# A change to a kernel

A Trainium2 kernel in raw Bass. Each change is traced through the code before it is run; then its result is given, and at the end why.

## The inputs

From the reference program:

~~~python
kernel_name = 'mk_decoder_preln_d2_seqx_r4_66f58d'
~~~

The reference program's inputs, by name, type and shape:

~~~text
x: float32 [8, 512, 256]
ctx_1024: float32 [8, 512, 256]
mask_BxS2_bf1: bool [8, 512]
L0_attn_q_w: float32 [256, 256]
L0_attn_q_b: float32 [256]
L0_attn_k_w: float32 [256, 256]
L0_attn_k_b: float32 [256]
L0_attn_v_w: float32 [256, 256]
L0_attn_v_b: float32 [256]
L0_attn_pk_w: float32 [256, 256]
L0_attn_pk_b: float32 [256]
L0_attn_pv_w: float32 [256, 256]
L0_attn_pv_b: float32 [256]
L0_xattn_W_q: float32 [256, 256]
L0_xattn_W_kv: float32 [256, 512]
L0_xattn_W_c: float32 [256, 256]
L0_ffn_w_gate: float32 [1024, 256]
L0_ffn_w_up: float32 [1024, 256]
L0_ffn_w_down: float32 [256, 1024]
L1_attn_W_qkv: float32 [256, 3072]
L1_attn_W_out: float32 [1024, 256]
L1_xattn_Wq: float32 [256, 256]
L1_xattn_bq: float32 [256]
L1_xattn_Wk: float32 [256, 256]
L1_xattn_bk: float32 [256]
L1_xattn_Wv: float32 [256, 256]
L1_xattn_bv: float32 [256]
L1_xattn_Wo: float32 [256, 256]
L1_xattn_bo: float32 [256]
L1_ffn_router_W: float32 [256, 8]
L1_ffn_router_b: float32 [8]
L1_ffn_W1: float32 [8, 256, 1024]
L1_ffn_b1: float32 [8, 1024]
L1_ffn_W2: float32 [8, 1024, 256]
L1_ffn_b2: float32 [8, 256]
~~~

## The kernel

This version passes the check below. Parts that the changes do not touch are left out, as marked.

~~~python
from contextlib import ExitStack
import numpy as np
import concourse.bass as bass
from concourse import mybir
F32 = mybir.dt.float32
BF16 = mybir.dt.bfloat16
F32R = mybir.dt.float32r
I32 = mybir.dt.int32
U32 = mybir.dt.uint32
U8 = mybir.dt.uint8
ALU = mybir.AluOpType
ACT = mybir.ActivationFunctionType
AX = mybir.AxisListType
P = 128
B, T, C = 8, 512, 256
NT = T // P
KC = C // P
NX = B * NT
H = 16
EPS = 1e-5
MASKED = -1e9
NEG = -1e30
class Loop:
    def __init__(self, sem, per, before=0):
        self.sem, self.per, self.before = sem, per, before
    def credit(self, eng):
        if self.before:
            eng.wait_ge(self.sem, self.before)
        if self.per > self.before:
            eng.sem_inc(self.sem, self.per - self.before)
    def wait(self, eng, it, k):
        if it is not None:
            assert self.per + k > 0
            eng.wait_ge(self.sem, it * self.per + (self.per + k))
        elif k > 0:
            eng.wait_ge(self.sem, k)
class Space:
    def __init__(self, nc, ctx, name):
        self.nc, self.ctx, self.name, self.sems = nc, ctx, name, []
    def sb(self, name, shape, dt=F32):
        return self.ctx.enter_context(self.nc.sbuf_tensor(f"{self.name}_{name}", shape, dt))
    def ps(self, name, shape, dt=F32):
        return self.ctx.enter_context(self.nc.psum_tensor(f"{self.name}_{name}", shape, dt))
    def sem(self, name):
        self.sems.append(self.ctx.enter_context(self.nc.semaphore(f"{self.name}_{name}")))
        return self.sems[-1]
    def clear(self):
        with self.nc.Block() as block:
            @block.sync
# ... lines 50 to 94 stand in the diff
    PER_G = UNITS // GROUPS
    LEAD = 13
    QROWS, MROWS = 3 * D + 1, 3 * D + 3
    NQK = 4
    QK_ORDER = (1, 0, 3, 2)
    SLOTS, BANKS, PTS = 3, 2, 10
    ident = consts["ident"]
    scale = float(D) ** -0.5
# ... lines 103 to 158 left out
        return sorted((st for st in at if st[0] in kinds), key=when)
# ... lines 160 to 175 left out
    bank, emptied, holder, open_value = {}, {}, [None] * BANKS, None
    used, turn_of = [-1] * BANKS, 0
    for n, st in enumerate(pe_steps):
        if st[0] in ("max", "exact"):
# ... lines 180 to 187 left out
    slot, reused, seen = {}, {}, []
    for st in pe_steps:
        if st[0] in ("max", "exact"):
# ... lines 191 to 212 left out
    for st in pe_steps:
# ... lines 214 to 219 left out
    with ExitStack() as ctx:
        s = Space(nc, ctx, name)
        h_tok = x_mem[:, 0:NT, :]
        hT, cT = s.sb("hT", [P, KC, T]), s.sb("cT", [P, 2, KC, T])
# ... lines 224 to 226 left out
        parts = s.sb("parts", [P, NQK, 2, T], F32R)
        qs, ks = s.sb("qs", [P, PAIRS, T], F32R), s.sb("ks", [P, PAIRS, T], F32R)
        ones = s.sb("ones", [2, T], F32R)
        nmax = s.sb("nmax", [P, 2, 4, 2 * NT])
# ... lines 231 to 235 left out
        stats, mv, rstd, half, eps = s.sb("stats", [P, NT, 6]), s.sb("mv", [P, NT, 2]), s.sb("rstd", [P, NT]), s.sb("half", [P, NT]), s.sb("eps", [P, NT])
        minus, shift = s.sb("minus", [P, NT]), s.sb("shift", [P, NT])
# ... lines 238 to 240 left out
        W = s.ps("W", [P, BANKS, 512])
        s_load, s_set, s_pad, s_qmask, s_init = s.sem("load"), s.sem("set"), s.sem("pad"), s.sem("qmask"), s.sem("init")
# ... lines 243 to 246 left out
        s_full, s_act, s_dve = s.sem("full"), s.sem("by_act"), s.sem("by_dve")
        s_guarded, s_maxed, s_scored, s_exped, s_valued = (s.sem(n) for n in ("guarded", "maxed", "scored", "exped", "valued"))
        s_stat, s_root, s_htok, s_high, s_mhi, s_inv = (s.sem(n) for n in ("stat", "root", "htok", "high", "mhi", "inv"))
# ... lines 250 to 266 left out
        def stack_dmas(eng, g, which, r, parts_of, sem):
            qk = g // 2 * 2 + which
            stack = (qs, ks)[which]
            pair = slice(2 * g, 2 * g + 2)
# ... lines 271 to 644 left out
            def _(pe):
                pe_program(pe)
            @block.scalar
            def _(act):
                act_program(act)
            @block.vector
            def _(dve):
                dve_program(dve)
            @block.gpsimd
            def _(pool):
                pool_program(pool)
            @block.sync
            def _(sp):
                sp_program(sp)
        s.clear()
def window_attention(nc, name, x_mem, consts, wq_d, wk_d, wv_d, wo_d, ctx_d, rope, bias_d):
    D, R, PAIRS, GROUPS = 16, 2, H // 2, H // 4
# ... lines 662 to 666 left out
    NQK = 4
    QK_ORDER = (1, 0, 3, 2)
    SLOTS, BANKS, PTS = 2, 4, 8
    ident, ident_bf = consts["ident"], consts["ident_bf"]
    scale = float(D) ** -0.5
# ... lines 672 to 733 left out
        return sorted((st for st in at if st[0] in kinds), key=when)
# ... lines 735 to 751 left out
    bank, emptied, holder, open_value = {}, {}, [None] * BANKS, None
    used, turn_of = [-1] * BANKS, 0
    for n, st in enumerate(pe_steps):
        if st[0] in COVERS + ("max", "exact"):
# ... lines 756 to 763 left out
    slot, reused, seen = {}, {}, []
    for st in pe_steps:
        if st[0] in COVERS:
# ... lines 767 to 789 left out
    for st in pe_steps:
# ... lines 791 to 799 left out
        h_tok = x_mem[:, 0:NT, :]
        hT, cT = s.sb("hT", [P, KC, T]), s.sb("cT", [P, 2, KC, T])
# ... lines 802 to 804 left out
        parts = s.sb("parts", [P, NQK, 2, T], F32R)
        qs, ks = s.sb("qs", [P, PAIRS, T], F32R), s.sb("ks", [P, PAIRS, T], F32R)
        ones = s.sb("ones", [2, T], F32R)
        nmax = s.sb("nmax", [P, 2, 4, 2 * NT])
# ... lines 809 to 813 left out
        stats, mv, rstd, half, eps = s.sb("stats", [P, NT, 6]), s.sb("mv", [P, NT, 2]), s.sb("rstd", [P, NT]), s.sb("half", [P, NT]), s.sb("eps", [P, NT])
        minus, shift = s.sb("minus", [P, NT]), s.sb("shift", [P, NT])
        bqk, bqs = s.sb("bqk", [P, 3 * KC]), s.sb("bqs", [P, KC])
        bvs, bo = s.sb("bvs", [P, KC, P]), s.sb("bo", [P, C])
        band = s.sb("band", [P, 2, 4, 2 * P], BF16)
        band32 = PT[:, 0:2, :, :].rearrange("p h r (i c) -> p h (r i) c", i=2)
        S = s.ps("S", [P, SLOTS, R, 512])
        W = s.ps("W", [P, BANKS, 512])
        s_load, s_set, s_pad, s_ones, s_init = s.sem("load"), s.sem("set"), s.sem("pad"), s.sem("ones"), s.sem("init")
# ... lines 823 to 827 left out
        s_full, s_act, s_dve = s.sem("full"), s.sem("by_act"), s.sem("by_dve")
        s_guarded, s_maxed, s_scored, s_exped, s_valued = (s.sem(n) for n in ("guarded", "maxed", "scored", "exped", "valued"))
        s_stat, s_root, s_htok, s_high, s_mhi, s_inv = (s.sem(n) for n in ("stat", "root", "htok", "high", "mhi", "inv"))
# ... lines 831 to 1258 left out
            def _(pe):
                pe_program(pe)
            @block.scalar
            def _(act):
                act_program(act)
            @block.vector
            def _(dve):
                dve_program(dve)
            @block.gpsimd
            def _(pool):
                pool_program(pool)
            @block.sync
            def _(sp):
                sp_program(sp)
        s.clear()
def self_attention(nc, x_mem, consts, wq_d, wk_d, wv_d, wo_d):
    D = 64
# ... lines 1276 to 1278 left out
    ident = consts["ident"]
    scale = float(D) ** -0.5
    def plan(which):
        steps = []
# ... lines 1283 to 1322 left out
    def drained_by(kind):
        return "act" if kind in ("v", "mt") else "dve"
# ... lines 1325 to 1328 left out
    for kind in ("exact", "max", "av", "sum"):
        counted[kind] = lambda k, kind=kind: k == kind
    class Pass:
        def __init__(self, which, prev=None):
# ... lines 1333 to 1342 left out
    first, last = Pass("first", whole), Pass("last", whole)
    BANKS = 3
    with ExitStack() as ctx:
        s = Space(nc, ctx, "self1")
        h_tok = x_mem[:, 0:NT, :]
# ... lines 1348 to 1352 left out
        nmax = s.sb("nmax", [P, NT, P])
# ... lines 1354 to 1360 left out
        stats, mv, rstd, half, eps = s.sb("stats", [P, NT, 6]), s.sb("mv", [P, NT, 2]), s.sb("rstd", [P, NT]), s.sb("half", [P, NT]), s.sb("eps", [P, NT])
        minus, shift = s.sb("minus", [P, NT]), s.sb("shift", [P, NT])
# ... lines 1363 to 1365 left out
        W = s.ps("W", [P, BANKS, 512])
        s_load, s_set, s_cast, s_low = s.sem("load"), s.sem("set"), s.sem("cast"), s.sem("low")
# ... lines 1368 to 1371 left out
        ring_full = loop("ring_full", "ring")
        drained = {"act": loop("drained_act", "act"), "dve": loop("drained_dve", "dve")}
        split = loop("split", "split")
        scored, exped = loop("scored", "exact"), loop("exped", "exact")
# ... lines 1376 to 1379 left out
        normed, s_stat, rooted = Loop(s.sem("normed"), NT, NT), Loop(s.sem("stat"), 2 * NT, 2 * NT), Loop(s.sem("rooted"), 4, 4)
# ... lines 1381 to 1385 left out
            def _(sp):
                for t, d, sem in zip(raw, (wq_d, wk_d, wv_d), s_weight):
                    sp.dma_start(t, d.rearrange("(k p) n -> p k n", p=P)).then_inc(sem, 16)
                sp.dma_start(wo[:, :, :], wo_d.rearrange("(k p) n -> p k n", p=P)).then_inc(s_load, 16)
            @block.vector
            def _(dve):
                dve.memset(half[:, :], -0.5).then_inc(s_set, 1)
                dve.memset(eps[:, :], EPS).then_inc(s_set, 1)
                dve.memset(minus[:, :], -1.0).then_inc(s_set, 1)
                dve.memset(ones[:, :], 1.0).then_inc(s_set, 1)
                dve.memset(ones_r[:, :].bitcast(F32), 1.0).then_inc(s_set, 1)
                dve.memset(nmax[:, :, :], 0.0).then_inc(s_set, 1)
# ... lines 1398 to 1506 left out
        def scalar_steps(act, b, order):
            for st in order.steps:
# ... lines 1509 to 1516 left out
                if kind == "htok":
# ... lines 1518 to 1522 left out
                    for i in range(NT):
                        act.activation(h_tok[:, i, :], next_x(b, i), ACT.Identity, bias=shift[:, i:i + 1],
                                       scale=rstd[:, i:i + 1]).then_inc(normed.sem, 1)
# ... lines 1526 to 1545 left out
        def vector_steps(dve, b, order):
            n_max = 0
            done = drained["dve"].sem
            for st in order.steps:
# ... lines 1550 to 1584 left out
                elif kind == "out":
                    ring_full.wait(dve, b, order.nth["ring"][st])
                    xt = x_mem[:, bass.ds(b * NT + (NT + n), 1), :].rearrange("p a c -> p (a c)")
                    dve.tensor_tensor(xt, bank_of(order, st)[:, 0:C], xt, ALU.add).then_inc(done, 1)
        def gpsimd_steps(pool, b, order):
            for kind, n, rel in order.steps:
                if kind == "stat":
# ... lines 1592 to 1598 left out
                    pool.tensor_tensor(shift[:, :], shift[:, :], minus[:, :], ALU.mult).then_inc(rooted.sem, 1)
# ... lines 1600 to 1607 left out
        with nc.Block() as block:
            @block.tensor
            def _(pe):
                tensor_steps(pe, None, first)
                for counter in (ring_full, scored, guarded, valued):
                    counter.credit(pe)
                with pe.Fori(0, B - 1) as b:
                    tensor_steps(pe, b, whole)
                tensor_steps(pe, B - 1, last)
            @block.scalar
            def _(act):
                scalar_steps(act, None, first)
                for counter in (drained["act"], split, exped, lifted, normed):
                    counter.credit(act)
                with act.Fori(0, B - 1) as b:
                    scalar_steps(act, b, whole)
                scalar_steps(act, B - 1, last)
            @block.vector
            def _(dve):
                vector_steps(dve, None, first)
                for counter in (drained["dve"], s_stat, maxed, scaled):
                    counter.credit(dve)
                with dve.Fori(0, B - 1) as b:
                    vector_steps(dve, b, whole)
                vector_steps(dve, B - 1, last)
            @block.gpsimd
            def _(pool):
                gpsimd_steps(pool, None, first)
                for counter in (rooted, added):
                    counter.credit(pool)
                with pool.Fori(0, B - 1) as b:
                    gpsimd_steps(pool, b, whole)
# ... lines 1640 to 1663 stand in the diff
            last = max(m for m in range(len(self.before.steps)) if m % self.banks == n)
            self.before.wait_drained(pe, it, self.before.steps[last], -1)
        return self.bank(st)
    def wait_full(self, eng, it, st, iterations=0):
        self.full.wait(eng, it, self.place[st] + 1 + iterations * self.full.per)
    def wait_drained(self, eng, it, st, iterations=0):
        d = self.drained[self.engine(st)]
        d.wait(eng, it, self.nth[st] + iterations * d.per)
LOOKBACK, TOPK, PHRASE = 64, 16, 32
BAND = LOOKBACK + P
GONE = -3e38
def band_attention(nc, x_mem, consts, a):
    ident = consts["ident"]
    scale = float(C) ** -0.5
    def attending(h):
        two = (2 * h, 2 * h + 1)
# ... lines 1680 to 1706 stand in the diff
        pair, epair, nmax = s.sb("pair", [P, NT, 2]), s.sb("epair", [P, NT, 2]), s.sb("nmax", [P, NT])
        E = s.sb("E", [P, NT, BAND])
        Wt = s.sb("Wt", [P, NT, 2 * P])
        WT = s.sb("WT", [P, 2, 2 * P])
        sumb, total, rinv, wphr = s.sb("sumb", [P, NT]), s.sb("total", [P, NT]), s.sb("rinv", [P, NT]), s.sb("wphr", [P, NT])
        stats, mv, rstd = s.sb("stats", [P, NT, 6]), s.sb("mv", [P, NT, 2]), s.sb("rstd", [P, NT])
        half, eps = s.sb("half", [P, NT]), s.sb("eps", [P, NT])
# ... lines 1714 to 1755 stand in the diff
                    if n == 0:
                        ring.wait_drained(pe, b, ("norm", KC - 1), -1)
                    dst = ring.free_bank(pe, b, (kind, n))
                    for c in range(KC):
                        m = pe.matmul(dst, w3[:, c, n * P:(n + 1) * P], hT[:, c, :], start=(c == 0), stop=(c == KC - 1))
                    m.then_inc(ring.full.sem, 1)
                elif kind == "v":
# ... lines 1763 to 1765 left out
                    m.then_inc(ring.full.sem, 1)
                elif kind == "score":
                    if n == 0:
                        ring.wait_drained(pe, b, proj[-1])
                    ready.wait(pe, b, n + 1 - NT)
# ... lines 1771 to 1773 left out
                    m.then_inc(scored.sem, 1)
                elif kind == "norm":
                    dst = ring.free_bank(pe, b, (kind, n))
                    normed.wait(pe, b, NT)
                    for i in range(NT):
                        m = pe.transpose(dst[:, i * P:(i + 1) * P], h_tok[:, i, n * P:(n + 1) * P], ident)
                    m.then_inc(ring.full.sem, 1)
                elif kind == "flip":
                    dst = ring.free_bank(pe, b, (kind, n))
                    weighted.wait(pe, b, n + 1)
                    for k in range(0 if n else 1, 2):
                        m = pe.transpose(dst[:, k * P:(k + 1) * P], Wt[:, n, k * P:(k + 1) * P], ident)
                    m.then_inc(ring.full.sem, 1)
# ... lines 1787 to 1792 stand in the diff
                                  start=(k == first), stop=(k == 1))
                    for k in range(first, 2):
                        m = pe.matmul(dst[:, C:2 * C], phraseT[:, k, :], vv[:, n - 1 + k, C:2 * C],
                                      start=(k == first), stop=(k == 1))
                    m.then_inc(ring.full.sem, 1)
        def scalar_steps(act, b, order, ring):
            for st in order:
                kind, n = st
                if kind == "exp":
                    ready.wait(act, b, n + 1 - NT)
                    act.activation(E[:, n, :], Sm[:, n, :], ACT.Exp, bias=nmax[:, n:n + 1]).then_inc(exped.sem, 1)
                    act.activation(epair[:, n, :], pair[:, n, :], ACT.Exp, bias=nmax[:, n:n + 1]).then_inc(exped.sem, 1)
# ... lines 1805 to 1807 left out
                src, done = ring.bank(st), ring.drained["act"].sem
                if kind == "proj":
                    which, c = n // KC, n % KC
                    if which == 0:
                        act.activation(qT[:, c, :], src, ACT.Identity, bias=b3s[:, c:c + 1], scale=scale).then_inc(done, 1)
                    else:
                        act.activation(kk[:, c, which - 1, LOOKBACK:], src, ACT.Identity, bias=b3[:, n:n + 1]).then_inc(done, 1)
# ... lines 1815 to 1822 stand in the diff
                n_done[0] += 1
                ins.then_inc(stepped.sem, 1)
            def stepped_through(before_search=False):
# ... lines 1826 to 1833 stand in the diff
                    step(dve.tensor_tensor(Sm[:, i, :], S[:, i, 0:BAND], bias[:, 0 if i == 0 else 1, :], ALU.add))
                    for t, at in enumerate((shift, phrase)):
                        step(dve.tensor_tensor_reduce(junk[:, 2 * (i % 2) + t, :], S[:, i, t * BAND:(t + 1) * BAND], at[:, :], 1.0, 0.0,
                                                      ALU.mult, ALU.add, pair[:, i, t:t + 1]))
                stepped_through(True)
# ... lines 1839 to 1846 left out
                dve.sem_inc(ready.sem, len(two))
# ... lines 1848 to 1853 left out
            def weigh(two):
# ... lines 1855 to 1859 left out
                for i in two:
                    dve.scalar_tensor_tensor(out=Wt[:, i, P - LOOKBACK:], in0=shift[:, :], scalar=epair[:, i, 0:1], in1=E[:, i, :],
                                             op0=ALU.mult, op1=ALU.add).then_inc(weighted.sem, 1)
# ... lines 1863 to 1867 left out
                if two[0] == 0:
                    step(dve.tensor_scalar(rinv[:, 0:1], rinv[:, 0:1], after_first[:, :], None, ALU.mult))
                    stepped_through()
                for i in two:
                    step(dve.tensor_scalar(wphr[:, i:i + 1], epair[:, i, 1:2], rinv[:, i:i + 1], None, ALU.mult))
                stepped_through()
# ... lines 1874 to 1891 stand in the diff
                    weigh((2 * n, 2 * n + 1))
# ... lines 1893 to 1942 stand in the diff
FC = INNER // P
def ternary_ffn(nc, x_mem, consts, a):
    ident_bf = consts["ident_bf"]
    HALVES = 2
    order = []
# ... lines 1948 to 1954 left out
    ending = [("raise", NT - 1), ("turn_p", NT - 2), ("quant", NT - 1), ("down", NT - 2), ("turn_p", NT - 1), ("down", NT - 1)]
    ring_steps = [st for st in order if st[0] in ("turn_x", "turn_p", "down")]
    def drained_by(kind, n):
        return "dve" if kind == "down" else "act"
    with ExitStack() as ctx:
# ... lines 1960 to 1965 left out
        h_tok = s.sb("h_tok", [P, NT, C])
# ... lines 1967 to 1975 left out
        stats, mv, rstd = s.sb("stats", [P, NT, 6]), s.sb("mv", [P, NT, 2]), s.sb("rstd", [P, NT])
        half, eps = s.sb("half", [P, NT]), s.sb("eps", [P, NT])
        GU = s.ps("GU", [P, 2, 2, 512])
        W = s.ps("W", [P, 4, 512])
        s_load, s_set, s_fence = s.sem("load"), s.sem("set"), s.sem("fence")
        s_sum, s_tot, s_q = s.sem("sum"), s.sem("tot"), s.sem("q")
        ring = Ring(s, W, 4, ring_steps, drained_by)
# ... lines 1983 to 1989 left out
        s_stat = Loop(s.sem("stat"), 2 * NT)
        rooted = Loop(s.sem("rooted"), 2)
        stepped = Loop(s.sem("stepped"), 5 * NT + 5)
# ... lines 1993 to 2018 left out
        s_first, s_p1, s_p2, s_p3 = s.sem("first"), s.sem("first_root"), s.sem("first_q"), s.sem("first_turned")
        with nc.Block() as block:
            @block.sync
            def _(sp):
                for n in names:
                    k = KC if n != "down" else FC
                    sp.dma_start(w[n][:, :].rearrange("p (k n) -> p k n", k=k),
                                 a[f"L0_ffn_w_{n}T"].rearrange("(k p) n -> p k n", p=P)).then_inc(s_load, 16)
# ... lines 2027 to 2065 left out
            def _(pool):
                pool.wait_ge(s_set, 2)
                pool.wait_ge(s_first, 2 * NT)
                pool.tensor_tensor(rstd[:, :], mv[:, :, 1], eps[:, :], ALU.add).then_inc(s_p1, 1)
                pool.wait_ge(s_p1, 1)
                pool.tensor_tensor(rstd[:, :], rstd[:, :], half[:, :], ALU.pow).then_inc(s_p1, 1)
            @block.tensor
            def _(pe):
                pe.wait_ge(s_p2, 1)
                turn_x(pe, s_p3)
                pe.wait_ge(s_set, 4)
                pe.wait_ge(s_sum, 3)
                pe.matmul(W[:, 0, 0:3], ones[:, :], part[:, :], start=True, stop=True).then_inc(s_tot, 1)
            @block.scalar
            def _(act):
                act.wait_ge(s_p3, 1)
                act.copy(hqT[:, :, :].rearrange("p c t -> p (c t)"), W[:, ring.place[("turn_x", 0)] % 4, :].bitcast(BF16)).then_inc(s_p3, 1)
# ... lines 2083 to 2142 left out
            def next_tile(i):
                return x_mem[:, bass.ds(b * NT + (2 * NT + i), 1), :].rearrange("p a c -> p (a c)")
# ... lines 2145 to 2191 left out
            def _(pe):
                for sem in (ring.full, gated):
                    sem.credit(pe)
                with pe.Fori(0, B) as b:
                    tensor_steps(pe, b, order)
                tensor_steps(pe, B, ending)
            @block.scalar
            def _(act):
                for sem in (ring.drained["act"], silued, raised):
                    sem.credit(act)
                with act.Fori(0, B) as b:
                    scalar_steps(act, b, order)
                scalar_steps(act, B, ending)
            @block.vector
            def _(dve):
                for sem in (ring.drained["dve"], multiplied, scaled, quantised, x_quantised, s_stat, stepped, refreshed):
                    sem.credit(dve)
                with dve.Fori(0, B) as b:
                    vector_steps(dve, b, order)
                vector_steps(dve, B, ending)
            @block.gpsimd
            def _(pool):
                rooted.credit(pool)
                with pool.Fori(0, B) as b:
                    s_stat.wait(pool, b, 2 * NT)
                    pool.tensor_tensor(rstd[:, :], mv[:, :, 1], eps[:, :], ALU.add).then_inc(rooted.sem, 1)
                    rooted.wait(pool, b, 1)
                    pool.tensor_tensor(rstd[:, :], rstd[:, :], half[:, :], ALU.pow).then_inc(rooted.sem, 1)
# ... lines 2220 to 2237 left out
def route(nc, x_all, consts, a, sorted_rows, W2, b1T, b2B, owner, s_w, s_bias):
    ident = consts["ident"]
    E = EXPERTS
# ... lines 2241 to 2246 left out
        hT = s.sb("hT", [P, 2, C])
# ... lines 2248 to 2253 left out
        cnt, tiles, start, end = s.sb("cnt", [P, E]), s.sb("tiles", [P, E]), s.sb("start", [P, 2, E]), s.sb("end", [P, E])
        over, own = s.sb("over", [P, SLOTS + AHEAD, E]), s.sb("own", [P, SLOTS + AHEAD])
        stats = consts["spare"][:, 3 * NX * E:3 * NX * E + NX * 6].rearrange("p (t s) -> p t s", s=6)
        mv, rstd = s.sb("mv", [P, NX, 2]), s.sb("rstd", [P, NX])
        half = s.sb("half", [P, NX])
        tr = s.ps("tr", [P, 2, 512])
# ... lines 2260 to 2262 left out
        s_load, s_set, s_stat, s_mv, s_root, s_h = (s.sem(n) for n in ("load", "set", "stat", "mv", "root", "h"))
        s_tr, s_hT, s_lg, s_lgd = (s.sem(n) for n in ("tr", "hT", "lg", "lgd"))
# ... lines 2265 to 2409 left out
def experts(nc, s, consts, a, sorted_rows, out, W2, b1T, b2B, owner, s_w, s_bias):
    DEEP = 3
    assert SLOTS % DEEP == 0 and AHEAD >= 2
    ident = consts["ident"]
# ... lines 2414 to 2422 left out
    s_turned, s_moved, s_first, s_act, s_dve, s_second, s_y = (s.sem(n) for n in ("turned", "moved", "first", "by_act", "by_dve", "second", "y"))
# ... lines 2424 to 2450 left out
        def _(sp):
            for n in range(DEEP):
                sp.dma_start(xs[:, n, :], tiles[n, :, 0:C]).then_inc(s_loaded[n], 16)
                load_w1(sp, n, expert_of(sp, n))
            for n in range(DEEP):
                sp.dma_start(rest[:, n, :], tiles[n, :, C:ROW]).then_inc(s_rest[n], 16)
        @block.tensor
        def _(pe):
            pe.wait_ge(s_loaded[0], 16)
            turn(pe, 0)
            pe.wait_ge(s_moved, 1)
            pe.wait_ge(s_w1[0], 16)
            first_product(pe, 0)
            pe.wait_ge(s_loaded[1], 16)
            turn(pe, 1)
# ... lines 2466 to 2476 left out
        def _(dve):
            e = expert_of(dve, 0)
            dve.wait_ge(s_bias, 32)
            dve.wait_ge(s_first, 1)
            relu_by_dve(dve, 0, e)
            dve.sem_inc(s_y, 1)
        @block.gpsimd
        def _(pool):
            pool.sem_inc(s_freed, DEEP)
    with nc.Block() as block:
# ... lines 2487 to 2504 left out
        def _(act):
            with act.Fori(0, SLOTS // DEEP) as t:
                for j in range(DEEP):
                    e_next = expert_of(act, t * DEEP + (j + 1))
                    act.wait_ge(s_first, t * DEEP + (j + 2))
                    relu_by_act(act, j + 1, e_next)
                    act.wait_ge(s_turned, t * DEEP + (j + 3))
                    copy_x(act)
# ... lines 2513 to 2527 left out
        def _(pool):
            for n in range(SLOTS):
                pool.wait_ge(s_y, n + 2)
                pool.indirect_dma_start(out=out, out_offset=bass.IndirectOffsetOnAxis(ap=rest[:, n % DEEP, TOKEN - C:TOKEN - C + 1].bitcast(I32), axis=0),
                                        in_=y[:, n % DEEP, :], in_offset=None, bounds_check=B * T - 1, oob_is_err=False).then_inc(s_stored, 16)
                pool.wait_ge(s_stored, 16 * (n + 1))
                pool.sem_inc(s_freed, 1)
# ... lines 2535 to 2551 left out
def build(nc, a, outs, phases=("band", "cross0", "ffn", "self", "cross1", "moe")):
    with ExitStack() as ctx:
        s = Space(nc, ctx, "all")
        x_mem = s.sb("x", [P, NT + NX + NT, C])
        x_all = x_mem[:, NT:, :]
        ident, ident_bf = s.sb("ident", [P, P]), s.sb("ident_bf", [P, P], BF16)
        s_x, s_c, s_id = s.sem("x"), s.sem("c"), s.sem("ident")
        consts = {"ident": ident[:, :], "ident_bf": ident_bf[:, :], "window_band": a["window_band"], "lows_d": a["lows"],
                  "x_loaded": s_x, "spare": x_mem[:, 0:NT, :].rearrange("p n c -> p (n c)")}
        with nc.Block() as block:
# ... lines 2562 to 2573 stand in the diff
                dve.memset(x_mem[:, NT + NX:, :], 0.0).then_inc(s_c, 1)
                dve.wait_ge(s_id, 16)
                dve.tensor_copy(ident_bf[:, :], ident[:, :]).then_inc(s_c, 1)
                dve.wait_ge(s_c, 3)
        if "band" in phases:
            band_attention(nc, x_mem, consts, a)
# ... lines 2580 to 2588 left out
                             a["ctx_T"], (a["cos1"], a["sin1"], a["turn1"]),
                             (a["L1_xattn_bqkv"], a["L1_xattn_bo"]))
        if "moe" in phases:
            mixture(nc, x_all, consts, a, outs)
        else:
            with nc.Block() as block:
# ... lines 2595 to 2601 stand in the diff
    d = np.arange(P) % 32 // 2
    w = f(1.0) / f(10000.0) ** (np.arange(1, D + 1, 2, dtype=f) / f(D))
    ang = np.arange(1, T + 1, dtype=f)[None, :] * w[(d // 2)][:, None]
    sign0 = np.where(d % 2 == 0, -1.0, 1.0)[:, None]
    cos0, sin0 = np.cos(ang).astype(f), (np.sin(ang) * sign0).astype(f)
    turn0 = np.zeros((P, P), f)
    turn0[np.arange(P) ^ 2, np.arange(P)] = 1
    half = D // 2
# ... lines 2610 to 2617 left out
def spread_order():
    D = C // H
# ... lines 2620 to 2649 left out
    c["slot_no"] = np.broadcast_to(np.arange(SLOTS + AHEAD, dtype=f), (P, SLOTS + AHEAD)).copy()
    return c
def laid_out(inputs):
    a = {k: np.asarray(v) for k, v in inputs.items()}
    m = shape_constants()
# ... lines 2655 to 2663 stand in the diff
    for n in ("gate", "up", "down"):
        m[f"L0_ffn_w_{n}T"] = a[f"L0_ffn_w_{n}"].T
    qkv = a["L1_attn_W_qkv"].reshape(C, -1, 3)
    for n, name in enumerate("qkv"):
        m[f"L1_attn_W_{name}"] = qkv[:, :, n]
    m["L1_attn_W_out"] = a["L1_attn_W_out"]
    for n in "qkvo":
        order = spread if n in "qk" else slice(None)
# ... lines 2672 to 2678 left out
def program(nc, arrays, phases=None):
# ... lines 2680 to 2690 left out
~~~

## The check

Each version is built for the chip and then run in the instruction-level simulator with its race detector on. The run must end, and the outputs must be finite and agree with the reference within bounds. A version can fail by a data race, a semaphore race, a deadlock, NaN or inf, wrong values, a read of memory that it has not written, or a refusal by the build. The simulator fills memory that was never written with NaN and refuses most reads of bytes that still belong to an earlier tile.

## Change 1, to the kernel above

~~~diff
--- before.py
+++ after.py
@@ -50,45 +50,6 @@
             def _(sp):
                 for sem in self.sems:
                     sp.sem_clear(sem)
-def first_norm(nc, name, x_all, ident, h_tok, hT, tr):
-    with ExitStack() as ctx:
-        s = Space(nc, ctx, name + "_first")
-        stats, mv, rstd = s.sb("stats", [P, NT, 6]), s.sb("mv", [P, NT, 2]), s.sb("rstd", [P, NT])
-        half = s.sb("half", [P, NT])
-        s_stats, s_mv, s_pool, s_h, s_tr, s_ev = (s.sem(n) for n in ("stats", "mv", "pool", "h", "tr", "ev"))
-        with nc.Block() as block:
-            @block.vector
-            def _(dve):
-                for i in range(NT):
-                    dve.bn_stats(stats[:, i, :], x_all[:, i, :]).then_inc(s_stats, 1)
-                dve.wait_ge(s_stats, NT)
-                for i in range(NT):
-                    dve.bn_aggr(mv[:, i, :], stats[:, i, :]).then_inc(s_mv, 1)
-                dve.wait_ge(s_tr, 2)
-                dve.tensor_copy(hT[:, 1, :], tr[:, 1, :]).then_inc(s_ev, 1)
-            @block.gpsimd
-            def _(pool):
-                pool.memset(half[:, :], -0.5).then_inc(s_pool, 1)
-                pool.wait_ge(s_mv, NT)
-                pool.tensor_scalar(rstd[:, :], mv[:, :, 1], EPS, None, ALU.add).then_inc(s_pool, 1)
-                pool.wait_ge(s_pool, 2)
-                pool.tensor_tensor(rstd[:, :], rstd[:, :], half[:, :], ALU.pow).then_inc(s_pool, 1)
-                pool.wait_ge(s_pool, 3)
-                for i in range(NT):
-                    pool.tensor_scalar(h_tok[:, i, :], x_all[:, i, :], mv[:, i, 0:1], rstd[:, i:i + 1],
-                                       ALU.subtract, ALU.mult).then_inc(s_h, 1)
-            @block.tensor
-            def _(pe):
-                pe.wait_ge(s_h, NT)
-                for c in range(KC):
-                    for i in range(NT):
-                        t = pe.transpose(tr[:, c, i * P:(i + 1) * P], h_tok[:, i, c * P:(c + 1) * P], ident)
-                    t.then_inc(s_tr, 1)
-            @block.scalar
-            def _(act):
-                act.wait_ge(s_tr, 1)
-                act.copy(hT[:, 0, :], tr[:, 0, :]).then_inc(s_ev, 1)
-        s.clear()
 def spread_attention(nc, name, x_mem, consts, wq_d, wk_d, wv_d, wo_d, ctx_d, rope, mask_d):
     D, R, PAIRS, GROUPS = 16, 2, H // 2, H // 4
     UNITS = PAIRS * NT
@@ -1640,24 +1601,34 @@
                 gpsimd_steps(pool, B - 1, last)
         s.clear()
 class Ring:
-    def __init__(self, s, tensor, banks, steps, drained_by, before=None):
+    def __init__(self, s, tensor, banks, steps, drained_by, before=None, start=(), banks_of=None):
         self.tensor, self.banks, self.steps = tensor, banks, steps
         self.before = before or self
         self.who = [drained_by(*st) for st in steps]
         self.place = {st: n for n, st in enumerate(steps)}
+        self.banks_of = banks_of
         self.engines = sorted(set(self.who))
         self.nth, seen = {}, {e: 0 for e in self.engines}
         for st, e in zip(steps, self.who):
             seen[e] += 1
             self.nth[st] = seen[e]
-        self.full = before.full if before else Loop(s.sem("ring_full"), len(steps))
-        self.drained = before.drained if before else {e: Loop(s.sem("drained_" + e), seen[e]) for e in self.engines}
+        started = {e: sum(drained_by(*st) == e for st in start) for e in self.engines}
+        shared = before or banks_of
+        self.full = shared.full if shared else Loop(s.sem("ring_full"), len(steps), len(start))
+        self.drained = shared.drained if shared else {e: Loop(s.sem("drained_" + e), seen[e], started[e]) for e in self.engines}
     def engine(self, st):
         return self.who[self.place[st]]
+    def bank_no(self, st):
+        return (self.banks_of or self).place[st] % self.banks
     def bank(self, st):
-        return self.tensor[:, self.place[st] % self.banks, :]
+        return self.tensor[:, self.bank_no(st), :]
     def free_bank(self, pe, it, st):
         n = self.place[st]
+        if self.banks_of:
+            users = [t for t in self.steps[:n] if self.bank_no(t) == self.bank_no(st)]
+            if users:
+                self.wait_drained(pe, it, users[-1])
+            return self.bank(st)
         if n >= self.banks:
             self.wait_drained(pe, it, self.steps[n - self.banks])
         else:
@@ -1680,27 +1651,30 @@
         return ([("exp", n) for n in two] + [("weigh", h)], [("flip", n) for n in two], [("out", n) for n in two])
     (weigh0, flip0, out0), (weigh1, flip1, out1) = attending(0), attending(1)
     proj = [("proj", n) for n in range(3 * KC)]
-    order = proj[:2] + weigh0 + [("stat", 0)] + proj[2:4] + flip0 + proj[4:5] + out0 + weigh1 + [("htok", 0)]
-    order += flip1 + proj[5:] + out1 + [("score", i) for i in range(NT)]
-    order += [("v", 0), ("choose", 0)] + [("v", i) for i in range(1, NT)] + [("choose", 1)]
-    order += [("norm", c) for c in range(KC)]
-    ending = weigh0 + flip0 + out0 + weigh1 + flip1 + out1
+    scores, values = [("score", i) for i in range(NT)], [("v", i) for i in range(NT)]
+    turned = [("norm", c) for c in range(KC)]
+    order = weigh0 + weigh1 + [("stat", 0)] + proj + flip0 + out0 + scores + [("choose", 0)] + values + [("choose", 1)]
+    order += turned + flip1 + out1
+    starting = [st for st in order if st[0] in ("stat", "proj", "score", "choose", "v", "norm")]
+    ending = weigh0 + weigh1 + flip0 + out0 + flip1 + out1
     def in_ring(steps):
         return [st for st in steps if st[0] in ("proj", "flip", "out", "v", "norm")]
     def drained_by(kind, n):
-        return "act" if kind in ("proj", "flip", "norm") else "dve"
+        return "dve" if kind == "out" else "act"
     with ExitStack() as ctx:
         s = Space(nc, ctx, "band")
         w3 = s.sb("w3", [P, KC, 3 * C])
         wvv = s.sb("wvv", [P, KC, 2 * C])
         b3, b3s, bvv = s.sb("b3", [P, 3 * KC]), s.sb("b3s", [P, KC]), s.sb("bvv", [P, 2 * C])
+        table = s.sb("table", [P, 4 * BAND + 2 * P + 1])
         h_tok, hT = s.sb("h_tok", [P, NT, C]), s.sb("hT", [P, KC, T])
         qT = s.sb("qT", [P, KC, T])
         kk = s.sb("kk", [P, KC, 2, LOOKBACK + T])
         vv = s.sb("vv", [P, NT, 2 * C])
-        bias, shift, phrase = s.sb("bias", [P, 2, BAND]), s.sb("shift", [P, BAND]), s.sb("phrase", [P, BAND])
-        phraseT = s.sb("phraseT", [P, 2, P])
-        after_first = s.sb("after_first", [P, 1])
+        bias = table[:, 0:2 * BAND].rearrange("p (n k) -> p n k", n=2)
+        shift, phrase = table[:, 2 * BAND:3 * BAND], table[:, 3 * BAND:4 * BAND]
+        phraseT = table[:, 4 * BAND:4 * BAND + 2 * P].rearrange("p (n k) -> p n k", n=2)
+        after_first = table[:, 4 * BAND + 2 * P:]
         junk = s.sb("junk", [P, 4, BAND])
         Sm, taken8, taken16 = s.sb("Sm", [P, NT, BAND]), s.sb("taken8", [P, 2, BAND]), s.sb("taken16", [P, NT, BAND])
         best8, next8 = s.sb("best8", [P, NT, 8]), s.sb("next8", [P, NT, 8])
@@ -1714,42 +1688,69 @@
         S = s.ps("S", [P, NT, 512])
         W = s.ps("W", [P, 4, 512])
         s_load, s_set, s_fence, s_b3s = s.sem("load"), s.sem("set"), s.sem("fence"), s.sem("b3s")
-        ring = Ring(s, W, 4, in_ring(order), drained_by)
+        s_stat0, s_root0, s_h0, s_turn0 = (s.sem(n) for n in ("stat0", "root0", "h0", "turn0"))
+        ring = Ring(s, W, 4, in_ring(order), drained_by, start=in_ring(starting))
+        first_ring = Ring(s, W, 4, in_ring(starting), drained_by, banks_of=ring)
         last_ring = Ring(s, W, 4, in_ring(ending), drained_by, ring)
-        scored = Loop(s.sem("scored"), NT)
-        ready = Loop(s.sem("ready"), NT)
+        scored = Loop(s.sem("scored"), NT, NT)
+        ready = Loop(s.sem("ready"), NT, NT)
         exped = Loop(s.sem("exped"), 2 * NT)
         weighted = Loop(s.sem("weighted"), NT)
-        s_stat = Loop(s.sem("stat"), 2 * NT)
-        rooted, normed = Loop(s.sem("rooted"), 2), Loop(s.sem("normed"), NT)
-        stepped = Loop(s.sem("stepped"), NT * 12 + NT // 2 + 1)
-        N_LOADS = 18
+        biased = Loop(s.sem("biased"), NT, NT)
+        s_stat = Loop(s.sem("stat"), 2 * NT, 2 * NT)
+        rooted, normed = Loop(s.sem("rooted"), 2, 2), Loop(s.sem("normed"), NT, NT)
+        CHOOSE = 16
+        stepped = Loop(s.sem("stepped"), NT * 12 + NT // 2 + 1, 2 * CHOOSE)
+        s_x = consts["x_loaded"]
+        N_LOADS = 5
         with nc.Block() as block:
             @block.sync
             def _(sp):
-                loads = [(w3[:, :, n * C:(n + 1) * C], a[f"L0_attn_{w}_wT"].rearrange("(k p) n -> p k n", p=P))
-                         for n, w in enumerate(("q", "k", "pk"))]
-                loads += [(wvv[:, :, n * C:(n + 1) * C], a[f"L0_attn_{w}_wT"].rearrange("(k p) n -> p k n", p=P))
-                          for n, w in enumerate(("v", "pv"))]
-                loads += [(b3[:, n * KC + c:n * KC + c + 1], a[f"L0_attn_{w}_b"][c * P:(c + 1) * P].unsqueeze(1))
-                          for n, w in enumerate(("q", "k", "pk")) for c in range(KC)]
-                loads += [(bvv[:, n * C:(n + 1) * C], a[f"L0_attn_{w}_b"].unsqueeze(0).partition_broadcast(P))
-                          for n, w in enumerate(("v", "pv"))]
-                loads += [(bias[:, :, :], a["band_bias"]), (shift[:, :], a["band_shift"]), (phrase[:, :], a["phrase"]),
-                          (phraseT[:, :, :], a["phrase_T"]), (after_first[:, :], a["after_first"])]
-                assert len(loads) == N_LOADS, len(loads)
-                for dst, src in loads:
+                for dst, src in ((w3[:, :, :], a["L0_attn_w3"].rearrange("(k p) n -> p k n", p=P)), (b3[:, :], a["L0_attn_b3"]),
+                                 (table[:, :], a["band_table"]), (wvv[:, :, :], a["L0_attn_wvv"].rearrange("(k p) n -> p k n", p=P)),
+                                 (bvv[:, :], a["L0_attn_bvv"].unsqueeze(0).partition_broadcast(P))):
                     sp.dma_start(dst, src).then_inc(s_load, 16)
+                for n in range(1, B):
+                    sp.dma_start(x_mem[:, NT + n * NT:NT + (n + 1) * NT, :],
+                                 a["x"][n * T:(n + 1) * T, :].rearrange("(n p) c -> p n c", p=P)).then_inc(s_x, 16)
             @block.vector
             def _(dve):
-                dve.memset(half[:, :], -0.5).then_inc(s_set, 1)
-                dve.memset(eps[:, :], EPS).then_inc(s_set, 1)
+                dve.wait_ge(s_x, 16)
+                for i in range(NT):
+                    dve.bn_stats(stats[:, i, :], x_mem[:, NT + i, :]).then_inc(s_stat0, 1)
+                dve.wait_ge(s_stat0, NT)
+                for i in range(NT):
+                    dve.bn_aggr(mv[:, i, :], stats[:, i, :]).then_inc(s_stat0, 1)
                 dve.memset(kk[:, :, :, 0:LOOKBACK], 0.0).then_inc(s_set, 1)
                 dve.memset(Wt[:, :, 0:P - LOOKBACK], 0.0).then_inc(s_set, 1)
-                for t in (Sm, taken16, pair, vv):
-                    dve.memset(t[:, :, :], 0.0).then_inc(s_set, 1)
-                dve.memset(nmax[:, :], 0.0).then_inc(s_set, 1)
-        first_norm(nc, "band", x_mem[:, NT:, :], ident, h_tok, hT, W)
+                dve.wait_ge(s_root0, 4)
+                for i in range(NT):
+                    dve.tensor_scalar(h_tok[:, i, :], x_mem[:, NT + i, :], mv[:, i, 0:1], rstd[:, i:i + 1],
+                                      ALU.subtract, ALU.mult).then_inc(s_h0, 1)
+                dve.wait_ge(s_turn0, 2)
+                dve.tensor_copy(hT[:, 1, :], W[:, 1, :]).then_inc(s_set, 1)
+            @block.gpsimd
+            def _(pool):
+                pool.memset(half[:, :], -0.5).then_inc(s_root0, 1)
+                pool.memset(eps[:, :], EPS).then_inc(s_root0, 1)
+                pool.wait_ge(s_root0, 2)
+                pool.wait_ge(s_stat0, 2 * NT)
+                pool.tensor_tensor(rstd[:, :], mv[:, :, 1], eps[:, :], ALU.add).then_inc(s_root0, 1)
+                pool.wait_ge(s_root0, 3)
+                pool.tensor_tensor(rstd[:, :], rstd[:, :], half[:, :], ALU.pow).then_inc(s_root0, 1)
+            @block.tensor
+            def _(pe):
+                pe.wait_ge(s_h0, NT)
+                for c in range(KC):
+                    for i in range(NT):
+                        m = pe.transpose(W[:, c, i * P:(i + 1) * P], h_tok[:, i, c * P:(c + 1) * P], ident)
+                    m.then_inc(s_turn0, 1)
+            @block.scalar
+            def _(act):
+                act.wait_ge(s_turn0, 1)
+                act.copy(hT[:, 0, :], W[:, 0, :]).then_inc(s_b3s, 1)
+                act.wait_ge(s_load, 16 * N_LOADS)
+                act.activation(b3s[:, :], b3[:, 0:KC], ACT.Identity, scale=scale).then_inc(s_b3s, 1)
         def tensor_steps(pe, b, order, ring):
             for kind, n in order:
                 if kind == "proj":
@@ -1787,6 +1788,7 @@
                 elif kind == "out":
                     dst = ring.free_bank(pe, b, (kind, n))
                     ring.wait_drained(pe, b, ("flip", n))
+                    biased.wait(pe, b, n + 1 - NT)
                     first = 0 if n else 1
                     for k in range(first, 2):
                         pe.matmul(dst[:, 0:C], WT[:, n % 2, k * P:(k + 1) * P], vv[:, n - 1 + k, 0:C],
@@ -1815,8 +1817,14 @@
                 elif kind == "flip":
                     first = 0 if n else P
                     act.copy(WT[:, n % 2, first:], src[:, first:2 * P]).then_inc(done, 1)
+                elif kind == "v":
+                    act.copy(vv[:, n, :], src).then_inc(done, 1)
                 elif kind == "norm":
                     act.copy(hT[:, n, :], src).then_inc(done, 1)
+        def tile_of(b, n, ahead):
+            if b is None:
+                return x_mem[:, (1 + ahead) * NT + n, :]
+            return x_mem[:, bass.ds(b * NT + ((2 + ahead) * NT + n), 1), :].rearrange("p a c -> p (a c)")
         def vector_steps(dve, b, order, ring):
             n_done = [0]
             def step(ins):
@@ -1826,8 +1834,6 @@
                 stepped.wait(dve, b, n_done[0])
                 if before_search:
                     dve.sem_inc(s_fence, 1)
-            def next_tile(i):
-                return x_mem[:, bass.ds(b * NT + (2 * NT + i), 1), :].rearrange("p a c -> p (a c)")
             def choose(two):
                 for i in two:
                     scored.wait(dve, b, i + 1)
@@ -1874,18 +1880,13 @@
             for st in order:
                 kind, n = st
                 if kind == "stat":
+                    normed.wait(dve, b, 0)
                     for i in range(NT):
-                        dve.bn_stats(stats[:, i, :], next_tile(i)).then_inc(s_stat.sem, 1)
+                        dve.bn_stats(stats[:, i, :], tile_of(b, i, 1)).then_inc(s_stat.sem, 1)
                     s_stat.wait(dve, b, NT)
                     dve.sem_inc(s_fence, 1)
                     for i in range(NT):
                         dve.bn_aggr(mv[:, i, :], stats[:, i, :]).then_inc(s_stat.sem, 1)
-                elif kind == "htok":
-                    rooted.wait(dve, b, 2)
-                    ring.wait_full(dve, b, ("norm", KC - 1), -1)
-                    for i in range(NT):
-                        dve.tensor_scalar(h_tok[:, i, :], next_tile(i), mv[:, i, 0:1], rstd[:, i:i + 1],
-                                          ALU.subtract, ALU.mult).then_inc(normed.sem, 1)
                 elif kind == "choose":
                     choose((2 * n, 2 * n + 1))
                 elif kind == "weigh":
@@ -1893,50 +1894,64 @@
                 elif kind == "out":
                     ring.wait_full(dve, b, st)
                     src, done = ring.bank(st), ring.drained["dve"].sem
-                    xt = x_mem[:, bass.ds(b * NT + n, 1), :].rearrange("p a c -> p (a c)")
+                    xt = tile_of(b, n, -1)
                     step(dve.scalar_tensor_tensor(out=xt, in0=src[:, 0:C], scalar=rinv[:, n:n + 1], in1=xt, op0=ALU.mult, op1=ALU.add))
                     stepped_through()
                     dve.scalar_tensor_tensor(out=xt, in0=src[:, C:2 * C], scalar=wphr[:, n:n + 1], in1=xt, op0=ALU.mult, op1=ALU.add).then_inc(done, 1)
+            assert order is ending or n_done[0] == (2 * CHOOSE if order is starting else stepped.per), n_done
+        def gpsimd_steps(pool, b, order, ring):
+            for kind, n in order:
+                if kind == "stat":
+                    s_stat.wait(pool, b, 2 * NT)
+                    normed.wait(pool, b, 0)
+                    pool.tensor_tensor(rstd[:, :], mv[:, :, 1], eps[:, :], ALU.add).then_inc(rooted.sem, 1)
+                    rooted.wait(pool, b, 1)
+                    pool.tensor_tensor(rstd[:, :], rstd[:, :], half[:, :], ALU.pow).then_inc(rooted.sem, 1)
+                    rooted.wait(pool, b, 2)
+                    ring.wait_full(pool, b, ("norm", KC - 1), -1)
+                    for i in range(NT):
+                        pool.tensor_scalar(h_tok[:, i, :], tile_of(b, i, 1), mv[:, i, 0:1], rstd[:, i:i + 1],
+                                           ALU.subtract, ALU.mult).then_inc(normed.sem, 1)
                 elif kind == "v":
-                    ring.wait_full(dve, b, st)
-                    dve.tensor_tensor(vv[:, n, :], ring.bank(st), bvv[:, :], ALU.add).then_inc(ring.drained["dve"].sem, 1)
-            assert order is ending or n_done[0] == stepped.per, n_done
+                    ring.wait_drained(pool, b, (kind, n))
+                    pool.tensor_tensor(vv[:, n, :], vv[:, n, :], bvv[:, :], ALU.add).then_inc(biased.sem, 1)
         with nc.Block() as block:
             @block.tensor
             def _(pe):
+                pe.wait_ge(s_load, 16 * N_LOADS)
+                tensor_steps(pe, None, starting, first_ring)
                 for sem in (ring.full, scored):
                     sem.credit(pe)
-                pe.wait_ge(s_load, 16 * N_LOADS)
-                with pe.Fori(0, B) as b:
+                with pe.Fori(0, B - 1) as b:
                     tensor_steps(pe, b, order, ring)
-                tensor_steps(pe, B, ending, last_ring)
+                tensor_steps(pe, B - 1, ending, last_ring)
             @block.scalar
             def _(act):
+                act.wait_ge(s_b3s, 2)
+                scalar_steps(act, None, starting, first_ring)
                 for sem in (ring.drained["act"], exped):
                     sem.credit(act)
-                act.wait_ge(s_load, 16 * N_LOADS)
-                act.activation(b3s[:, :], b3[:, 0:KC], ACT.Identity, scale=scale).then_inc(s_b3s, 1)
-                act.wait_ge(s_b3s, 1)
-                with act.Fori(0, B) as b:
+                with act.Fori(0, B - 1) as b:
                     scalar_steps(act, b, order, ring)
-                scalar_steps(act, B, ending, last_ring)
+                scalar_steps(act, B - 1, ending, last_ring)
             @block.vector
             def _(dve):
-                for sem in (ring.drained["dve"], ready, weighted, s_stat, normed, stepped):
+                dve.wait_ge(s_load, 16 * N_LOADS)
+                dve.wait_ge(s_x, 32)
+                vector_steps(dve, None, starting, first_ring)
+                for sem in (ring.drained["dve"], ready, weighted, s_stat, stepped):
                     sem.credit(dve)
-                dve.wait_ge(s_load, 16 * N_LOADS)
-                dve.wait_ge(consts["x_loaded"], 32)
-                with dve.Fori(0, B) as b:
+                dve.wait_ge(s_x, 16 * B)
+                with dve.Fori(0, B - 1) as b:
                     vector_steps(dve, b, order, ring)
-                vector_steps(dve, B, ending, last_ring)
+                vector_steps(dve, B - 1, ending, last_ring)
             @block.gpsimd
             def _(pool):
-                rooted.credit(pool)
-                with pool.Fori(0, B) as b:
-                    s_stat.wait(pool, b, 2 * NT)
-                    pool.tensor_tensor(rstd[:, :], mv[:, :, 1], eps[:, :], ALU.add).then_inc(rooted.sem, 1)
-                    rooted.wait(pool, b, 1)
-                    pool.tensor_tensor(rstd[:, :], rstd[:, :], half[:, :], ALU.pow).then_inc(rooted.sem, 1)
+                gpsimd_steps(pool, None, starting, first_ring)
+                for sem in (rooted, normed, biased):
+                    sem.credit(pool)
+                with pool.Fori(0, B - 1) as b:
+                    gpsimd_steps(pool, b, order, ring)
         s.clear()
 ROUND = 1.5 * 2.0 ** 23
 INNER = 1024
@@ -2562,12 +2577,11 @@
             @block.sync
             def _(sp):
                 sp.dma_start(ident[:, :], a["ident"]).then_inc(s_id, 16)
-                for n, (first, end) in enumerate(((0, NT), (NT, NX))):
-                    sp.dma_start(x_all[:, first:end, :], a["x"][first * P:end * P, :].rearrange("(n p) c -> p n c", p=P)).then_inc(s_x, 16)
-                    if n == 0:
-                        sp.wait_ge(s_x, 16)
+                for n in range(1 if "band" in phases else B):
+                    sp.dma_start(x_all[:, n * NT:(n + 1) * NT, :],
+                                 a["x"][n * T:(n + 1) * T, :].rearrange("(n p) c -> p n c", p=P)).then_inc(s_x, 16)
                 if "band" not in phases:
-                    sp.wait_ge(s_x, 32)
+                    sp.wait_ge(s_x, 16 * B)
             @block.vector
             def _(dve):
                 dve.memset(x_mem[:, 0:NT, :], 0.0).then_inc(s_c, 1)
@@ -2595,7 +2609,7 @@
                 @block.sync
                 def _(sp):
                     sp.dma_start(outs.rearrange("(n p) c -> p n c", p=P), x_all[:, 0:NX, :]).then_inc(s_x, 16)
-                    sp.wait_ge(s_x, 48)
+                    sp.wait_ge(s_x, 16 * B + 16)
 def rotation_tables():
     D = C // H
     f = np.float32
@@ -2655,9 +2669,12 @@
     m["x"] = a["x"].reshape(B * T, C)
     m["ctx_T"] = a["ctx_1024"].transpose(0, 2, 1)
     m["mask"] = a["mask_BxS2_bf1"].view(np.uint8)
-    for n in ("q", "k", "v", "pk", "pv"):
-        m[f"L0_attn_{n}_wT"] = a[f"L0_attn_{n}_w"].T
-        m[f"L0_attn_{n}_b"] = a[f"L0_attn_{n}_b"]
+    m["L0_attn_w3"] = np.concatenate([a[f"L0_attn_{n}_w"].T for n in ("q", "k", "pk")], 1)
+    m["L0_attn_wvv"] = np.concatenate([a[f"L0_attn_{n}_w"].T for n in ("v", "pv")], 1)
+    m["L0_attn_b3"] = np.concatenate([a[f"L0_attn_{n}_b"].reshape(KC, P) for n in ("q", "k", "pk")]).T
+    m["L0_attn_bvv"] = np.concatenate([a[f"L0_attn_{n}_b"] for n in ("v", "pv")])
+    parts = [m.pop(n).reshape(P, -1) for n in ("band_bias", "band_shift", "phrase", "phrase_T", "after_first")]
+    m["band_table"] = np.concatenate(parts, 1)
     spread = spread_order()
     m["L0_xattn_W_q"], m["L0_xattn_W_c"] = a["L0_xattn_W_q"][:, spread], a["L0_xattn_W_c"]
     m["L0_xattn_W_k"], m["L0_xattn_W_v"] = a["L0_xattn_W_kv"][:, :C][:, spread], a["L0_xattn_W_kv"][:, C:]
~~~

### Trace

1. The hunks, in diff order.
 - `first_norm` is removed; its work moves into `band_attention`'s first Block with `s_stat0`, `s_root0`, `s_h0`, `s_turn0`.
 - `Ring` gains `start` and `banks_of`, `bank_no`, and a new branch in `free_bank`.
 - `order` is rearranged, `starting` is new, `ending` is rearranged; only "out" is drained by dve.
 - `table` replaces five constant tiles. `first_ring` is added, the Loops get `before` values, and `biased` is new.
 - Loads shrink to 5; SP issues x batches 1..7 on `s_x`. DVE, Pool, PE and ACT do the first norm.
 - "out" on PE waits on `biased`; ACT copies `vv`; Pool adds `bvv` and writes `h_tok`; `tile_of` is new.
 - The four programs run `starting`, then `Fori(0, B - 1)`; all but Pool's then run `ending`.
 - `build` issues only batch 0 and drops the wait inside its loop; its final counts become 16*B and 16*B + 16. Host packing is concatenated.

2. Ring order. There are 20 steps: proj 0..5, flip0,1 = 6,7, out0,1 = 8,9, v = 10..13, norm = 14,15, flip2,3 = 16,17, out2,3 = 18,19. Banks: proj 0,1,2,3,0,1; v 2,3,0,1; norm 2,3. `first_ring` has 12 steps and takes these banks. proj 4 (bank 0) waits proj 0; v0 (bank 2) waits proj 2; norm0 waits v0. Each reuse is closed by `self.wait_drained(pe, it, users[-1])`.

3. Credits. `full`: per 20, before 12, so PE waits 12 and adds 8. `drained["act"]`: per 16, before 12, so 12+4. `drained["dve"]`: 0+4. In trip 0, proj 0 waits for ("norm",1) at -1, which is 14. Only ACT's credit passes that, after `wait_ge(12)`, so banks 2 and 3 are empty although their dve wait of 3 or 4 is met by credit alone. The last call, it = 7, starts at 8*per, after seven trips plus the start. These counts agree.

4. Does Pool overwrite `h_tok` too early? In trip b it waits for norm 1 at -1, which is 20b+16; trip 0 needs the credit to reach that, past 12. In `starting`, k = 12-20 < 0 gives no wait, and the earlier Block has ended. This closes. Pool's operands `tile_of`, `mv`, `rstd`, `h_tok`, `vv` and `bvv` are all SBUF, so none breaks the rule that GpSimd cannot reach PSUM.

5. Moved constants. `table` is 4*192+256+1 = 1025 columns, and the slices 0:384, 384:576, 576:768, 768:1024, 1024: match the concatenation order `band_bias, band_shift, phrase, phrase_T, after_first`. `b3` as (6,128).T gives [128,6], with column n*KC+c as before. The source layouts of the popped arrays are partly left out. Removed memsets of `Sm`, `pair` and `nmax` are replaced by `starting` choosing batch 0 before weigh reads; `vv` is written by ACT and then Pool before out.

6. The `s_x` waits. Before the change SP issued batch 0, executed `sp.wait_ge(s_x, 16)`, and only then issued the remainder. At most one DMA was in flight on `s_x`, so 16 and 32 were exact. Now `build` issues batch 0 with no wait in the sync program. In the next Block SP issues five loads and then batches 1..7 with `.then_inc(s_x, 16)`, with no wait between any of them.

7. Can `dve.wait_ge(s_x, 16)` be met by increments other than batch 0's? SP never waits for batch 0; the Block boundary carries no printed wait on `s_x`, as the other waits in `build` are on `s_id` and `s_c`. Batch 0 and batch 1 may both be in flight. The Trainium skill on DMA states that each of up to 16 engines posts its own +1, that completion is not FIFO per issuing engine, and that two DMAs in flight sharing one semaphore let a wait pass before the first has landed. So 10 from batch 0 plus 6 from batch 1 would release `bn_stats` on unfinished rows.

8. `dve.wait_ge(s_x, 32)` before `starting` has the same shape: batches 1..7 are all outstanding, so 32 need not mean batches 0 and 1, while `tile_of(None, i, 1)` reads batch 1. The later `wait_ge(s_x, 16 * B)` is the full total of 128 and is exact, as is `s_load` at 80. Nothing closes the two intermediate waits.

9. `vv` across a trip. `order` now ends `... values + [("choose", 1)] + turned + flip1 + out1`, where `flip1` and `out1` are n = 2,3 of the current batch. Formerly `out1` stood before every "v". Trip 0: values of batch 1 go through `act.copy(vv[:, n, :], src)`. Then out2 of batch 0 reads `vv[:, n - 1 + k, ...]`, rows 1 and 2. Its bank wait is on step 14, norm 0, act count 13 of the trip, which follows v0..v3 at 9..12. So ACT has certainly overwritten these rows with batch 1.

10. Is Pool's add ordered with that read? out2 waits `biased` at 4b+3, already met by the previous batch. Pool's `vv[:, n, :] + bvv` for batch b+1 posts 4b+5 to 4b+8. norm waits on `normed`, which Pool raises in "stat", before its "v" steps. Nothing orders the add with PE's read of rows 1..3. That is a data race in trip 0, and the values are wrong in every loop trip even without it.

11. Remaining places. `WT` halves: flip2's full increment follows out0 and out1 on PE, whose matmuls complete in order, and ACT's wait for full lies in left-out lines. `mv` in "stat": `normed.wait(dve, b, 0)` holds for Pool's previous reads. `stepped` has before 32 and per 51; the choose body is partly left out, so its count rests on the assertion.

12. Weighing. Two independent faults stand: the `s_x` thresholds of 16 and 32 with several DMAs in flight, and the `vv` rows overwritten before out2 and out3. The first is met by the very first vector instruction of the phase, long before loop trip 0, so a semaphore race is the forecast. Should the checker treat these DMAs as ordered, the data race on `vv` between Pool and PE would come next, with wrong values behind it.

Verdict before the run: it fails with a semaphore race (chance of passing: 4 in 100).

### Result

The version failed with a semaphore race.

~~~text
SemaphoreRace: SP (I-82) increments semaphore 100:all_x from 16 to 32 and is not ordered after DVE (I-92)'s wait for it >= 16, which can be met by SP (I-53) (incremented it to 16) and also by this update: on hardware the wait may pass after either.
~~~

## Trying a fix

Steps 6 to 8 found it: `all_x` is `s_x`, SP I-82 is batch 1's load, I-53 batch 0's, DVE I-92 the wait for 16. SP must wait at 16 and 32 before issuing further. Steps 9 and 10 name the second fault: values must follow `out1`.

~~~diff
--- before.py
+++ after.py
@@ -1654,6 +1654,6 @@
     scores, values = [("score", i) for i in range(NT)], [("v", i) for i in range(NT)]
     turned = [("norm", c) for c in range(KC)]
-    order = weigh0 + weigh1 + [("stat", 0)] + proj + flip0 + out0 + scores + [("choose", 0)] + values + [("choose", 1)]
-    order += turned + flip1 + out1
+    order = weigh0 + weigh1 + [("stat", 0)] + proj + flip0 + out0 + flip1 + out1
+    order += scores + [("choose", 0)] + values + [("choose", 1)] + turned
     starting = [st for st in order if st[0] in ("stat", "proj", "score", "choose", "v", "norm")]
     ending = weigh0 + weigh1 + flip0 + out0 + flip1 + out1
@@ -1712,4 +1712,6 @@
                     sp.dma_start(dst, src).then_inc(s_load, 16)
                 for n in range(1, B):
+                    if n <= 2:
+                        sp.wait_ge(s_x, 16 * n)
                     sp.dma_start(x_mem[:, NT + n * NT:NT + (n + 1) * NT, :],
                                  a["x"][n * T:(n + 1) * T, :].rearrange("(n p) c -> p n c", p=P)).then_inc(s_x, 16)
~~~

Batches 1 and 2 are issued only after totals 16 and 32, so both DVE waits are exact; the later loads need only 128. With `out1` before the values, ACT's full wait on v follows PE's reads of `vv`. The ring keeps 20 steps and the starting banks 0,1,2,3,0,1,2,3,0,1,2,3, so credits of 8, 4 and 4 still fit. The risk lies in left-out waits tied to the old order. Chance of passing: 83 in 100.

The patched version passed the check.

The run confirms that the two edits together pass; neither was tested alone, so the `vv` hunk is not proven by a message, and the patched version was not run on a chip. It cures the fault. Given up are the overlap of the loads of batches 0, 1 and 2, and the late place of `flip1 + out1`. Separate semaphores would keep the former; putting both just before `values` would keep more of the latter. The placement just before `values` was not run.

## Why change 1 failed

The rule behind the message is this: an increment that can also meet a wait must be ordered after that wait, or after the increments that the wait counted. The earlier passing kernel was protected by SP waiting for 16 before issuing the second load.

The second rule is for a reused row: its refill must come after the last read of the old value. `vv` holds one batch, and formerly `out1` stood before the "v" steps.

A chip is at risk too: the Trainium skill on DMA says engines post separate +1s, and two DMAs in flight on one semaphore can pass a wait before the first has landed. `bn_stats` could then read rows not yet loaded.

The trace in hindsight. The forecast was right. Step 7 decided it, with step 6 supplying the removed SP wait. The result settles the doubt about the Block boundary: had it ordered batch 1's increment after batch 0's, the checker would not have reported the race. Step 8's wait for 32 has the same defect, but the message does not name it; the patched version closes it too. The second fault, in steps 9 and 10, showed in no message: the check stopped earlier, and the patched version mends it in the same patch. It rests on the printed `order`. Step 5 left the source array layouts open and step 11 the choose body, both partly in left-out lines. ACT's wait for full, on which the `vv` hunk also rests, is not printed either. The pass of the patched version speaks for all three.

To carry over. When a load is split into several DMAs on one semaphore, or a wait between their issues is dropped, check that every increment that a wait does not count is ordered after that wait, or after the increments that it counts; otherwise an intermediate threshold identifies no particular DMA. When steps are reordered, check that each single-buffered tile is still read before the next batch refills it.
